# A change to a kernel

A Trainium2 kernel in raw Bass. Each change is traced through the code before it is run; then its result is given, and at the end why.

## The inputs

From the reference program:

~~~python
kernel_name = 'mk_xattn_ffn_d1_seqx_r4_c7e211'
~~~

The reference program's inputs, by name, type and shape:

~~~text
x: float32 [4, 512, 1024]
ctx_4096: float32 [4, 64, 1024]
L0_xattn_Wq: float32 [1536, 1024]
L0_xattn_Wk: float32 [384, 1024]
L0_xattn_Wv: float32 [384, 1024]
L0_xattn_Wo: float32 [1024, 1536]
L0_ffn_w_gate: float32 [2752, 1024]
L0_ffn_w_up: float32 [2752, 1024]
L0_ffn_w_down: float32 [1024, 2752]
~~~

## The kernel

This version passes the check below. Parts that the changes do not touch are left out, as marked.

~~~python
import math
from contextlib import ExitStack
import concourse.bass as bass
from concourse import mybir
ALU = mybir.AluOpType
ACT = mybir.ActivationFunctionType
F32 = mybir.dt.float32
F16 = mybir.dt.float16
BF16 = mybir.dt.bfloat16
AX = mybir.AxisListType
P = 128
B = 4
T = 512
C = 64
S = T + C
D = 1024
KD = D // P
HD = 96
KV = 4
G = 4
H = KV * G
TT = T // P
ST = TT + 1
QC = 3
EPS = 1e-5
W_UP = 2.0 ** 6
O_UP = 2.0 ** 4
SCALE = float(HD) ** -0.5
P_UP = 10
M_UP = P_UP * math.log(2.0) / SCALE
NG = 3
NS = 4
EV = 16
I = 2752
QI = I // B
GU = 11
GU_LAST = 2 * QI - (GU - 1) * P
DN = 2
IC = -(-I // P)
I_LAST = I - (IC - 1) * P
QMAX = 127.0
S_MIN = 1e-8
MAGIC = 1.5 * 2.0 ** 23
TILES = B * TT
UNIT_STEPS = list(range(GU)) + [GU, GU + 2]
TURN_STEPS = [j + 1 for j in UNIT_STEPS[:GU]] + [j + 2 for j in UNIT_STEPS[GU:]]
NUNIT = GU + DN
def unit_shape(n):
    return (P if n < GU - 1 else GU_LAST, D) if n < GU else (P, I)
def unit_banks(n):
    return -(-unit_shape(n)[1] // 1024)
T_STEPS = (12, 13, 15, 16)
Q0_STEP = H + 2
STEPS = H + 3
PRO = [("T", t, h) for t in range(TT) for h in range(2)] + [("Q", 0, c) for c in range(QC)]
NPRO = len(PRO)
def opening():
    kv_uses = [("K", c, h) for c in range(QC) for h in range(2)] + [("V", s) for s in range(ST)]
    maxima = [("M", 0, g, t) for g in range(G) for t in range(ST)]
    uses = kv_uses[:2]
    for i, u in enumerate(kv_uses[2:]):
        after = (1, 1, 1, 1, 5, 5, 5, 1, 0)[i]
        uses += [u] + maxima[:after]
        maxima = maxima[after:]
        if u == ("V", 3):
            uses.append(("MT", 0))
    return uses
def max_uses(j):
    kv, g = j // G, j % G
    if g == 0 or kv + 1 >= KV:
        return []
    maxima = [("M", kv + 1, h, t) for h in range(G) for t in range(ST)]
    if g == 1:
        return list(zip(range(3, 10), maxima[:7]))
    if g == 2:
        return list(zip(range(2, 9), maxima[7:14]))
    return list(zip(range(0, 6), maxima[14:])) + [(7, ("MT", kv + 1))]
def bank_plan():
    uses = opening()
    for j in range(STEPS):
        uses += [u for _, u in max_uses(j)] + extra_uses(j)
    uses += wo_uses(KV - 1)
    return uses
def wo_uses(kv):
    return [("WO", kv, t, h) for h in range(2) for t in range(TT)]
def extra_uses(j):
    kv, g = j // G, j % G
    uses = []
    if g == 0 and kv + 1 < KV:
        uses += [("Q", kv + 1, c) for c in range(QC)]
    if g == 3 and kv in (1, 2):
        uses += wo_uses(kv - 1)
    if j in (H, H + 1):
        uses += wo_uses(KV - 2)[(j - H) * TT:(j - H + 1) * TT]
    uses += [("W", n, i) for n, at_step in enumerate(TURN_STEPS) if at_step == j for i in range(unit_banks(n))]
    if j in T_STEPS:
        uses += [("T", T_STEPS.index(j), h) for h in range(2)]
    if j == Q0_STEP:
        uses += [("Q", 0, c) for c in range(QC)]
    return uses
SPLITS = [("q", 2, 3), ("o", 0, 4), ("q", 3, 7), ("o", 1, 8), ("q", 0, 11), ("o", 2, 13),
          ("o_half", 0, H), ("o_half", 1, H + 1), ("q", 1, H + 2)]
NW0 = 4
HALF = QC * D // 2
def stage_plan():
    plan = []
    for j in range(STEPS):
        plan += [(s[:2], j) for s in SPLITS if s[2] == j]
        plan += [(("w", n), j) for n, at_step in enumerate(UNIT_STEPS) if at_step == j]
    return [p[0] for p in plan], [p[1] for p in plan]
STAGE, STAGE_STEP = stage_plan()
NW = len(STAGE)
assert NW % 2 == 0 and NW0 % 2 == 0
class Kept:
    def __init__(self, nc, ctx):
        def sb(name, shape, dt):
            return ctx.enter_context(nc.sbuf_tensor(name, shape, dt))
        self.ident = sb("ident", [P, P], F32)
        self.ident_b = sb("ident_b", [P, P], BF16)
        self.minus_half = sb("minus_half", [P, TT], F32)
        self.s_w = sb("s_w", [P, B * NUNIT], F32)
        self.w_first = sb("w_first", [P, 4 * QC * D], BF16)
        self.w_first_in = ctx.enter_context(nc.semaphore("w_first_in"))
        self.x2_out = ctx.enter_context(nc.semaphore("x2_out"))
def attention_phase(nc, x, ctxT, wqT, wkT, wvT, woT, w_gu, w_dn, x2, inv_d, gu_q, dn_q, kept):
    uses = bank_plan()
    at = {u: i for i, u in enumerate(uses)}
    NU = len(uses)
    with ExitStack() as ctx:
        def sb(name, shape, dt):
            return ctx.enter_context(nc.sbuf_tensor(name, shape, dt))
        def sem(name):
            return ctx.enter_context(nc.semaphore(name))
        def psum(name, shape, dt):
            return ctx.enter_context(nc.psum_tensor(name, shape, dt))
# ... lines 136 to 153 left out
        q_lo = sb("q_lo", [P, 2, G, T], F16)
        k_hi_all = sb("k_hi", [P, KV * S + C], F16)
        k_lo_all = sb("k_lo", [P, KV * S + C], F16)
        k_hi, k_lo = [k[:, 0:KV * S].rearrange("p (k s) -> p k s", k=KV) for k in (k_hi_all, k_lo_all)]
        v_hi = sb("v_hi", [P, ST, KV, HD + 1], F16)
        v_lo = sb("v_lo", [P, ST, KV, HD], F16)
        p_f = sb("p_f", [P, TT, T], F32)
        p_hi = sb("p_hi", [P, 2, ST, T], F16)
        p_lo = sb("p_lo", [P, TT, T], F16)
        o_hi = sb("o_hi", [P, 2, QC, T], F16)
        o_lo = sb("o_lo", [P, 2, QC, T], F16)
        o_tmp = sb("o_tmp", [P, QC, T], F32)
        o_raw = sb("o_raw", [P, 2, T], F32)
        sum_col = sb("sum_col", [P, TT], F32)
# ... lines 168 to 202 left out
        ev_hi = sem("ev_hi")
        ev_lo = sem("ev_lo")
        ctx_hi = sem("ctx_hi")
        ctx_lo = sem("ctx_lo")
# ... lines 207 to 218 left out
        acc_done = sem("acc_done")
        reader = {"T": ev_lo, "K": ev_lo, "Q": ev_lo, "V": v_done, "M": mx_red, "MT": m_neg, "W": w_copied,
                  "WO": acc_done}
        split_kinds = ("T", "K", "Q")
        def kind_uses(kind):
            same = split_kinds if kind in split_kinds else (kind,)
            return [u for u in uses if u[0] in same]
        place = {u: kind_uses(u[0]).index(u) for u in uses}
        count = {kind: len(kind_uses(kind)) for kind in reader}
        NEV, NACC, NM = count["T"], count["WO"], count["M"]
        block = ctx.enter_context(nc.Block())
        def chances(t):
            return p_f[:, t, :] if t < TT else o_tmp[0:C, 1, :]
        def bank(b, u):
            return ps_g[(PRO.index(u) if b is None else at[u]) % NG]
        def filled(eng, b, u):
            eng.wait_ge(g_done, PRO.index(u) + 1 if b is None else b * NU + (NPRO + at[u] + 1))
        def split_no(b, u):
            return PRO.index(u) + 1 if b is None else b * NEV + (NPRO + place[u] + 1)
        def token_tile(b, t):
            return x_acc[:, t, :] if b is None else xc[:, t % 2, :]
        def tile_no(b, t):
            return t if b is None else b * TT + (TT + t)
        def split_to(kind, k):
            if kind == "q":
                return wq_hi[:], wq_lo[:]
            cols = slice(k * HALF, (k + 1) * HALF) if kind == "o_half" else slice(0, 2 * HALF)
            return wo_hi[:, cols], wo_lo[:, cols]
        def staged(eng, b, n):
            eng.wait_ge(w_in_s[n % 2], (n // 2 + 1) * EV if b is None else b * (NW // 2 * EV) + (
                (NW0 // 2 + n // 2 + 1) * EV))
        def item_no(b, n):
            return n + 1 if b is None else b * NW + (NW0 + n + 1)
        @block.sync
        def _(sp):
            def load_stage(b, n):
                sp.wait_ge(w_out, item_no(b, n - 2))
                kind, k = STAGE[n]
                if kind == "w":
# ... lines 258 to 260 left out
                    sp.dma_start(w_in[0:rows, n % 2, 0:cols], src).then_inc(w_in_s[n % 2], EV)
                elif kind == "o_half":
                    sp.dma_start(w_in[:, n % 2, 0:HALF], woT[KV - 1, :, k * HALF:(k + 1) * HALF]).then_inc(
                        w_in_s[n % 2], EV)
                else:
                    sp.dma_start(w_in[:, n % 2, :], (wqT if kind == "q" else woT)[k]).then_inc(w_in_s[n % 2], EV)
            def store_tile(b, u):
                blocks = -(-unit_shape(u)[1] // P)
                last = ("W", u, unit_banks(u) - 1)
                sp.wait_ge(w_copied, b * count["W"] + (place[last] + 1))
                dst = gu_q[bass.ds(b * GU + u, 1)] if u < GU else dn_q[bass.ds(b * DN + (u - GU), 1)]
                sp.dma_start(dst.rearrange("o p c -> (o p) c"), w_t[:, 0:blocks * P]).then_inc(w_stored, EV)
            def load_tokens(b, t):
                if b is None:
                    if t >= 2:
                        sp.wait_ge(ln_y, t - 1)
                elif t >= 2:
                    filled(sp, b, ("T", t - 2, 1))
                else:
                    sp.wait_ge(g_done, b * NU + NPRO)
                row = t * P if b is None else ((b + 1) % B) * T + t * P
                sp.dma_start(token_tile(b, t), x[bass.ds(row, P), :]).then_inc(x_in[t % 2], EV)
            def sums_to_columns(b, j):
                sp.wait_ge(raw_done, b * H + (j + 2))
                sp.dma_start(sum_col[:], o_raw[HD:HD + 1, j % 2, :]).then_inc(sum_in, EV)
            def inverses_to_all(b, j):
                sp.wait_ge(inv_done, b * H + (j + 1))
                sp.dma_start(inv_d[j], inv_col[:]).then_inc(inv_out, EV)
                sp.wait_ge(inv_out, b * (H * EV) + (j + 1) * EV)
                sp.wait_ge(o_mul, b * H + (j + 2))
                sp.dma_start(inv_sum[0:HD, :], inv_d[j].rearrange("p i -> (p i)").partition_broadcast(HD)).then_inc(
                    inv_in, EV)
# ... lines 293 to 304 left out
            with sp.Fori(0, B) as b:
# ... lines 306 to 308 left out
                for j in range(STEPS):
                    if 2 <= j < STEPS - 1:
                        inverses_to_all(b, j - 2)
                    while loaded < NW and STAGE_STEP[loaded] <= j:
                        load_stage(b, loaded)
                        loaded += 1
# ... lines 315 to 323 left out
                    if 1 <= j <= H:
                        sums_to_columns(b, j - 1)
                    if loaded < NW and STAGE_STEP[loaded] <= j + 2 and loaded - 2 < sum(at <= j for at in STAGE_STEP) - 1:
                        load_stage(b, loaded)
                        loaded += 1
# ... lines 329 to 335 left out
                for h in range(2):
                    sp.wait_ge(acc_done, b * NACC + (NG + place[("WO", KV - 1, TT - 1, h)] + 1))
                    c = slice(h * 512, (h + 1) * 512)
                    sp.dma_start(x2[bass.ds(b * T, T), c].rearrange("(t p) d -> p t d", p=P), x_acc[:, :, c]).then_inc(
# ... lines 340 to 353 left out
            def power(b, t):
                pool.wait_ge(ln_st, tile_no(b, t) * 4 + 4)
                nc.gpsimd.tensor_tensor(rstd[:, t:t + 1], var_eps[:, t:t + 1], minus_half[:, t:t + 1],
                                        ALU.pow).then_inc(ln_pow, 1)
# ... lines 358 to 367 left out
        def _(pe):
            def claim(b, u):
                if b is None:
                    if PRO.index(u) >= NG:
                        pe.wait_ge(ev_lo, PRO.index(u) - NG + 1)
                elif at[u] >= NG:
                    v = uses[at[u] - NG]
                    before = {"WO": NG, "T": NPRO, "K": NPRO, "Q": NPRO}.get(v[0], 0)
                    pe.wait_ge(reader[v[0]], b * count[v[0]] + (place[v] + 1 + before))
                else:
                    pe.wait_ge(acc_done, b * NACC + (NG - (NU - 1 - at[u]) % NG))
                return bank(b, u)
            def three(o, pairs):
                for i, (l_hi, l_lo, r_hi, r_lo) in enumerate(pairs):
                    nc.tensor.matmul(o, l_hi, r_hi, start=(i == 0), stop=False)
                    nc.tensor.matmul(o, l_hi, r_lo, start=False, stop=False)
                    mm = nc.tensor.matmul(o, l_lo, r_hi, start=False, stop=(i == len(pairs) - 1))
                return mm
            def transposes(b, t, h):
                if h == 0:
                    pe.wait_ge(ln_y, tile_no(b, t) + 1)
                o = claim(b, ("T", t, h))
                for i in range(4):
                    c = (4 * h + i) * P
                    mm = nc.tensor.transpose(o[:, i * P:(i + 1) * P], token_tile(b, t)[:, c:c + P], ident[:])
                mm.then_inc(g_done, 1)
            def k_proj(b, q, h):
                o = claim(b, ("K", q, h))[:, 0:S // 2]
                s = slice(h * (S // 2), (h + 1) * (S // 2))
                ws = [slice(c * QC * P + q * P, c * QC * P + (q + 1) * P) for c in range(KD)]
                three(o, [(wk_hi[:, w], wk_lo[:, w], xnT_hi[:, c, s], xnT_lo[:, c, s])
                          for c, w in enumerate(ws)]).then_inc(g_done, 1)
            def v_proj(b, s):
                if s == 0:
                    pe.wait_ge(w_out, 3)
                rows = P if s < TT else C
                o = claim(b, ("V", s))[0:rows, 0:KV * HD]
                t = slice(s * P, s * P + rows)
                ws = [slice(c * KV * HD, (c + 1) * KV * HD) for c in range(KD)]
                three(o, [(xnT_hi[:, c, t], xnT_lo[:, c, t], wv_hi[:, w], wv_lo[:, w])
                          for c, w in enumerate(ws)]).then_inc(g_done, 1)
            def q_proj(b, kv, q):
                if b is None:
                    pe.wait_ge(w_out, 1)
                elif q == 0:
                    pe.wait_ge(w_out, item_no(b, -1 if kv == 1 else STAGE.index(("q", kv))))
                o = claim(b, ("Q", kv, q))
                ws = [slice(c * QC * P + q * P, c * QC * P + (q + 1) * P) for c in range(KD)]
                three(o[:], [(wq_hi[:, w], wq_lo[:, w], xnT_hi[:, c, 0:T], xnT_lo[:, c, 0:T])
                             for c, w in enumerate(ws)]).then_inc(g_done, 1)
            def max_scores(b, kv, g, t):
                if g == 0 and t == 0:
                    pe.wait_ge(ev_lo, split_no(b, ("Q", kv, QC - 1) if kv else ("K", 0, 1)))
                o = claim(b, ("M", kv, g, t))
                if t < TT:
                    mm = nc.tensor.matmul(o[:], q_hi[0:HD, kv % 2, g, t * P:(t + 1) * P], k_hi[0:HD, kv, 0:T],
                                          start=True, stop=True)
                else:
                    for i in range(TT):
                        mm = nc.tensor.matmul(o[:, i * C:(i + 1) * C], q_hi[0:HD, kv % 2, g, i * P:(i + 1) * P],
                                              k_hi[0:HD, kv, T:S], start=True, stop=True)
                mm.then_inc(g_done, 1)
            def max_rows(b, kv):
                o = claim(b, ("MT", kv))
                pe.wait_ge(mx_done, b * KV + (kv + 1))
                for t in range(TT):
                    mm = nc.tensor.transpose(o[0:G, t * P:(t + 1) * P], mx[:, t, :], ident[:])
                mm.then_inc(g_done, 1)
            def score_tile(b, j, t):
                kv, g = j // G, j % G
                if g == 0 and t == 0:
                    pe.wait_ge(m_in, b * (EV * KV) + (kv + 1) * EV)
                i = j * ST + t
                pe.wait_ge(p_done, b * (H * ST) + (i + 1))
                o = ps_s[i % NS][:]
                ks = slice(kv * S + t * P, kv * S + (t + 1) * P)
                nc.tensor.matmul(o, k_hi_all[0:HD + 1, ks], q_hi[0:HD + 1, kv % 2, g, :], start=True, stop=False)
                nc.tensor.matmul(o, k_hi_all[0:HD, ks], q_lo[0:HD, kv % 2, g, :], start=False, stop=False)
                nc.tensor.matmul(o, k_lo_all[0:HD, ks], q_hi[0:HD, kv % 2, g, :], start=False,
                                 stop=True).then_inc(s_done, 1)
            def pv_tile(b, j, t):
                kv = j // G
                if j == 0 and t == 0:
                    pe.wait_ge(v_done, b * ST + ST)
                if t == 0:
                    pe.wait_ge(raw_done, b * H + (j + 1))
# ... lines 454 to 465 left out
            def weight_transposes(b, u, g):
                rows, cols = unit_shape(u)
                o = claim(b, ("W", u, g)).bitcast(BF16)
                if g == 0:
                    pe.wait_ge(w_out, item_no(b, STAGE.index(("w", u))))
                for c in range(8 * g, min(8 * g + 8, -(-cols // P))):
                    w = min(P, cols - c * P)
                    at_c = (c - 8 * g) * P
                    mm = nc.tensor.transpose(o[0:w, at_c:at_c + rows], w_int[0:rows, c * P:c * P + w],
                                             ident_b[0:rows, 0:rows])
                mm.then_inc(g_done, 1)
            def out_proj(b, kv, t, h):
                if t == 0 and h == 0:
                    pe.wait_ge(o_lo_s, b * H + (kv + 1) * G)
                if t == 0 and (h == 0 or kv == KV - 1):
                    pe.wait_ge(w_out, item_no(b, STAGE.index(("o", kv) if kv < KV - 1 else ("o_half", h))))
                o = claim(b, ("WO", kv, t, h))
                ts = slice(t * P, (t + 1) * P)
                ws = [slice(h * HALF + c * 512, h * HALF + (c + 1) * 512) for c in range(QC)]
                three(o[:], [(o_hi[:, kv % 2, c, ts], o_lo[:, kv % 2, c, ts], wo_hi[:, w], wo_lo[:, w])
                             for c, w in enumerate(ws)]).then_inc(g_done, 1)
            step = {"T": transposes, "K": k_proj, "V": v_proj, "Q": q_proj, "M": max_scores, "MT": max_rows,
                    "WO": out_proj, "W": weight_transposes}
            pe.sem_inc(pv_done, 2)
            pe.wait_ge(consts, 4)
            pe.wait_ge(dconsts, 5)
            for u in PRO:
                if u == ("Q", 0, 0):
                    pe.wait_ge(ev_lo, 2 * TT)
                step[u[0]](None, *u[1:])
            pe.wait_ge(ev_lo, NPRO)
            pe.wait_ge(w_out, 2)
            with pe.Fori(0, B) as b:
                pe.wait_ge(ev_lo, b * NEV + NPRO)
                pe.wait_ge(ctx_lo, b + 1)
                for u in opening():
                    step[u[0]](b, *u[1:])
                for j in range(STEPS):
                    tiles = [(score_tile, j, t) for t in range(ST)] if j < H else []
                    tiles += [(pv_tile, j - 1, t) for t in range(ST)] if 1 <= j <= H else []
                    maxima = max_uses(j)
                    for i, (tile, head, t) in enumerate(tiles):
                        tile(b, head, t)
                        for after, u in maxima:
                            if after == i:
                                step[u[0]](b, *u[1:])
                    for u in extra_uses(j):
                        if u == ("Q", 0, 0):
                            pe.wait_ge(ev_lo, split_no(b, ("T", TT - 1, 1)))
                        step[u[0]](b, *u[1:])
                for u in wo_uses(KV - 1):
                    out_proj(b, *u[1:])
        q_pieces = {q: [(q, slice(0, HD), slice(0, HD)), (G - 1, slice(HD, P), slice(32 * q, 32 * q + 32))]
                    for q in range(QC)}
        def head_rows(t_sb, kv, g):
            return t_sb[0:HD, kv % 2, g, :] if g < QC else t_sb[HD:P, kv % 2, :, :]
        def tmp_rows(g):
            return o_tmp[0:HD, 0, :] if g < QC else o_tmp[HD:P, :, :]
        @block.scalar
        def _(act):
            DOWN = 1.0 / W_UP
            def w_split(hi, b, n):
                staged(act, b, n)
                nc.scalar.activation(hi, w_in[:, n % 2, 0:hi.shape[-1]], ACT.Copy, scale=W_UP).then_inc(w_up, 1)
            def query_hi(b, kv, q):
                u = ("Q", kv, q)
                filled(act, b, u)
                for head, rows, dst in q_pieces[q]:
                    ins = nc.scalar.activation(q_hi[dst, kv % 2, head, :], bank(b, u)[rows, :], ACT.Copy, scale=DOWN)
                ins.then_inc(ev_hi, 1)
            def neg_max(b, kv):
                u = ("MT", kv)
                filled(act, b, u)
                if kv:
                    act.wait_ge(m_in, b * (EV * KV) + kv * EV)
                nc.scalar.activation(m_row, bank(b, u)[0:G, :], ACT.Copy, bias=M_UP,
                                     scale=-1.0).then_inc(m_neg, 1)
                act.wait_ge(m_neg, b * KV + (kv + 1))
                nc.scalar.dma_start(q_hi[HD:HD + 1, kv % 2, :, :], m_row).then_inc(m_in, EV)
            def copy_raw(b, j):
                act.wait_ge(pv_done, b * H + (j + 3))
                act.wait_ge(o_mul, b * H + (j + 1))
                nc.scalar.activation(o_raw[0:HD + 1, j % 2, :], ps_o[0:HD + 1, :], ACT.Copy).then_inc(raw_done, 1)
            def lift(b, u):
                rows, cols = unit_shape(u)
                act.wait_ge(w_small, b * (3 * NUNIT) + 3 * (u + 1))
                w = w_in[0:rows, STAGE.index(("w", u)) % 2, 0:cols]
                nc.scalar.activation(w, w, ACT.Copy, bias=MAGIC, scale=w_inv[0:rows, :]).then_inc(w_up, 1)
# ... lines 554 to 568 left out
            def exps(b, j, some):
                if 0 in some:
                    act.wait_ge(pv_done, b * H + (j + 1))
                for t in some:
                    rows = P if t < TT else C
                    i = j * ST + t
                    act.wait_ge(s_done, b * (H * ST) + (i + 1))
                    act.wait_ge(p_split, b * (H * ST) + (i + 1))
                    nc.scalar.activation(chances(t), ps_s[i % NS][0:rows, :], ACT.Exp, scale=SCALE)
                    nc.scalar.activation(p_hi[0:rows, j % 2, t, :], ps_s[i % NS][0:rows, :], ACT.Exp,
                                         scale=SCALE).then_inc(p_done, 1)
            def out_hi(b, j):
                kv, g = j // G, j % G
                act.wait_ge(o_mul, b * H + (j + 3))
                if g == 0 and kv >= 2:
                    filled(act, b, ("WO", kv - 2, TT - 1, 1))
                nc.scalar.activation(head_rows(o_hi, kv, g), tmp_rows(g), ACT.Copy, scale=O_UP / W_UP).then_inc(o_hi_s, 1)
# ... lines 586 to 588 left out
            def tokens_hi(b, t, h):
                u = ("T", t, h)
                filled(act, b, u)
                nc.scalar.activation(xnT_hi[:, 4 * h:4 * h + 4, t * P:(t + 1) * P],
                                     bank(b, u).rearrange("p (k n) -> p k n", k=4), ACT.Copy).then_inc(ev_hi, 1)
            def context_hi(n):
                act.wait_ge(ctx_in_s, n * EV)
                nc.scalar.activation(xnT_hi[:, :, T:S], ctx_in[:], ACT.Copy).then_inc(ctx_hi, 1)
            def keys_hi(b, q, h):
                u = ("K", q, h)
                filled(act, b, u)
                for head, rows, dst in q_pieces[q]:
                    ins = nc.scalar.activation(k_hi[dst, head, h * (S // 2):(h + 1) * (S // 2)],
                                               bank(b, u)[rows, 0:S // 2], ACT.Copy, scale=DOWN)
                ins.then_inc(ev_hi, 1)
            def values(b, s):
                rows = P if s < TT else C
                u = ("V", s)
                filled(act, b, u)
                src = bank(b, u)[0:rows, 0:KV * HD].rearrange("p (k d) -> p k d", k=KV)
                ins = nc.scalar.activation(v_hi[0:rows, s, :, 0:HD], src, ACT.Copy)
                if s == TT:
                    ins = nc.scalar.activation(v_hi[rows:2 * rows, s, :, 0:HD], src, ACT.Copy)
                ins.then_inc(v_up, 1)
            step = {"T": tokens_hi, "K": keys_hi, "V": values, "Q": query_hi, "MT": neg_max, "W": weights_out}
            for u in PRO[:2 * TT]:
                step[u[0]](None, *u[1:])
                if u == ("T", 1, 1):
                    w_split(wq_hi[:], None, 0)
            context_hi(1)
            w_split(wk_hi, None, 1)
            for u in PRO[2 * TT:]:
                step[u[0]](None, *u[1:])
            w_split(wv_hi, None, 2)
            w_split(wq_hi[:], None, 3)
            def split_slices(b, j):
                for kind, k, at_step in SPLITS:
                    if at_step == j:
                        if kind == "o" and k:
                            filled(act, b, ("WO", k - 1, TT - 1, 1))
                        elif kind == "o_half":
                            filled(act, b, ("WO", KV - 2, TT - 1, k))
                        w_split(split_to(kind, k)[0], b, STAGE.index((kind, k)))
            with act.Fori(0, B) as b:
                for u in opening():
                    if u[0] in step:
                        step[u[0]](b, *u[1:])
                for j in range(STEPS):
                    if j < H:
                        exps(b, j, (0, 1))
                    if j - 1 in UNIT_STEPS[:GU]:
                        lift(b, UNIT_STEPS.index(j - 1))
                    if j < H:
                        exps(b, j, (2, 3, 4))
                    if j >= 3 and j < GU + 1:
                        out_hi(b, j - 3)
                    if j - 1 in UNIT_STEPS[GU:]:
                        lift(b, UNIT_STEPS.index(j - 1))
                    if (7, ("MT", j // G + 1)) in max_uses(j):
                        neg_max(b, j // G + 1)
                    if j < H:
                        split_slices(b, j)
                    if j >= GU + 1:
                        out_hi(b, j - 3)
                    if 1 <= j <= H:
                        copy_raw(b, j - 1)
                    for u in extra_uses(j):
                        if u[0] in step:
                            step[u[0]](b, *u[1:])
                    if j == T_STEPS[-1]:
                        context_hi(b + 2)
                    if j >= H:
                        split_slices(b, j)
        @block.vector
        def _(dve):
            DOWN = 1.0 / W_UP
            def w_split(hi, lo, b, n):
                dve.wait_ge(w_up, item_no(b, n))
                nc.vector.scalar_tensor_tensor(lo, w_in[:, n % 2, 0:hi.shape[-1]], W_UP, hi, ALU.mult,
                                               ALU.subtract).then_inc(w_out, 1)
            def low_part(b, u, lo, src, scale, hi):
                dve.wait_ge(ev_hi, split_no(b, u))
                nc.vector.scalar_tensor_tensor(lo, src, scale, hi, ALU.mult, ALU.subtract).then_inc(ev_lo, 1)
            def layernorm(b, t):
                first = tile_no(b, t) * 4
                dve.wait_ge(x_in[t % 2], (t // 2 + 1) * EV if b is None else b * (EV * TT // 2) + (
                    TT // 2 + t // 2 + 1) * EV)
                for h in range(2):
                    nc.vector.bn_stats(stats[:, t, h, :], token_tile(b, t)[:, h * 512:(h + 1) * 512]).then_inc(ln_st, 1)
                dve.wait_ge(ln_st, first + 2)
                dve.nop(nofuse=True)
                nc.vector.bn_aggr(mean_var[:, t, :], stats[:, t, :, :]).then_inc(ln_st, 1)
# ... lines 681 to 685 left out
            def tokens_lo(b, t, h):
                u = ("T", t, h)
                low_part(b, u, xnT_lo[:, 4 * h:4 * h + 4, t * P:(t + 1) * P],
                         bank(b, u).rearrange("p (k n) -> p k n", k=4), 1.0,
                         xnT_hi[:, 4 * h:4 * h + 4, t * P:(t + 1) * P])
            def context_lo(n):
                dve.wait_ge(ctx_hi, n)
                nc.vector.tensor_tensor(xnT_lo[:, :, T:S], ctx_in[:], xnT_hi[:, :, T:S], ALU.subtract).then_inc(
                    ctx_lo, 1)
            def keys_lo(b, q, h):
                s = slice(h * (S // 2), (h + 1) * (S // 2))
                u = ("K", q, h)
                dve.wait_ge(ev_hi, split_no(b, u))
                for head, rows, dst in q_pieces[q]:
                    ins = nc.vector.scalar_tensor_tensor(k_lo[dst, head, s], bank(b, u)[rows, 0:S // 2], DOWN,
                                                         k_hi[dst, head, s], ALU.mult, ALU.subtract)
                ins.then_inc(ev_lo, 1)
            def query_lo(b, kv, q):
                u = ("Q", kv, q)
                dve.wait_ge(ev_hi, split_no(b, u))
                for head, rows, dst in q_pieces[q]:
                    ins = nc.vector.scalar_tensor_tensor(q_lo[dst, kv % 2, head, :], bank(b, u)[rows, :], DOWN,
                                                         q_hi[dst, kv % 2, head, :], ALU.mult, ALU.subtract)
                ins.then_inc(ev_lo, 1)
            def values_lo(b, s):
                rows = P if s < TT else C
                u = ("V", s)
                dve.wait_ge(v_up, b * ST + (s + 1))
                nc.vector.tensor_tensor(v_lo[0:rows, s, :, :],
                                        bank(b, u)[0:rows, 0:KV * HD].rearrange("p (k d) -> p k d", k=KV),
                                        v_hi[0:rows, s, :, 0:HD], ALU.subtract).then_inc(v_done, 1)
            def chances_lo(b, j):
                dve.wait_ge(pv_done, b * H + (j + 2))
                for t in range(ST):
                    rows = P if t < TT else C
                    dst = p_lo[:, t, :] if t < TT else p_hi[rows:2 * rows, j % 2, t, :]
                    dve.wait_ge(p_done, b * (H * ST) + (NS + j * ST + t + 1))
                    nc.vector.tensor_tensor(dst, chances(t), p_hi[0:rows, j % 2, t, :],
                                            ALU.subtract).then_inc(p_split, 1)
            def max_part(b, kv, g, t):
                u = ("M", kv, g, t)
                filled(dve, b, u)
                if t < TT:
                    nc.vector.tensor_reduce(mx_parts[:, t, g, 0:1], bank(b, u)[:], AX.X, ALU.max).then_inc(mx_red, 1)
                else:
                    nc.vector.tensor_reduce(mx_parts[:, :, g, 1], bank(b, u)[:, 0:TT * C].rearrange(
                        "p (t c) -> p t c", t=TT), AX.X, ALU.max).then_inc(mx_red, 1)
                if t == TT and g == G - 1:
                    dve.wait_ge(mx_red, b * NM + (place[u] + 1))
                    nc.vector.tensor_reduce(mx[:], mx_parts[:], AX.X, ALU.max).then_inc(mx_done, 1)
            def invert(b, j):
                dve.wait_ge(sum_in, b * (H * EV) + (j + 1) * EV)
                nc.vector.reciprocal(inv_col[:], sum_col[:]).then_inc(inv_done, 1)
            def normalise(b, j):
                dve.wait_ge(inv_in, b * (H * EV) + (j + 1) * EV)
                if j:
                    dve.wait_ge(o_lo_s, b * H + j)
                if j % G < QC:
                    ins = nc.vector.tensor_tensor(tmp_rows(j % G), o_raw[0:HD, j % 2, :], inv_sum[0:HD, :], ALU.mult)
                else:
                    for c in range(QC):
                        r = slice(32 * c, 32 * c + 32)
                        ins = nc.vector.tensor_tensor(o_tmp[HD:P, c, :], o_raw[r, j % 2, :], inv_sum[r, :], ALU.mult)
                ins.then_inc(o_mul, 1)
# ... lines 750 to 763 left out
            def round_off(b, u):
                rows, cols = unit_shape(u)
                n = STAGE.index(("w", u))
                dve.wait_ge(w_up, item_no(b, n))
                nc.vector.tensor_scalar(w_int[0:rows, 0:cols], w_in[0:rows, n % 2, 0:cols], MAGIC, None,
                                        ALU.subtract).then_inc(w_out, 1)
            def out_lo(b, j):
                kv, g = j // G, j % G
                dve.wait_ge(o_hi_s, b * H + (j + 1))
                nc.vector.scalar_tensor_tensor(head_rows(o_lo, kv, g), tmp_rows(g), O_UP / W_UP, head_rows(o_hi, kv, g),
                                               ALU.mult, ALU.subtract).then_inc(o_lo_s, 1)
            def add_out(b, kv, t, h):
                u = ("WO", kv, t, h)
                filled(dve, b, u)
                if kv == 0 and t == 0 and h == 0:
                    dve.wait_ge(acc_in, b * EV + EV)
                if kv:
                    dve.wait_ge(acc_done, b * NACC + (NG + place[("WO", kv - 1, t, h)] + 1))
                xs = x_acc[:, t, h * 512:(h + 1) * 512]
                nc.vector.scalar_tensor_tensor(xs, bank(b, u)[:], 1.0 / (W_UP * O_UP), xs, ALU.mult,
                                               ALU.add).then_inc(acc_done, 1)
            nc.vector.memset(k_hi_all[HD:P, 0:KV * S], 1.0).then_inc(dconsts, 1)
            nc.vector.memset(k_hi_all[:, KV * S:], 0.0).then_inc(dconsts, 1)
            nc.vector.memset(k_lo_all[:, KV * S:], 0.0).then_inc(dconsts, 1)
            nc.vector.memset(v_hi[:, :, :, HD:HD + 1], 1.0).then_inc(dconsts, 1)
            nc.vector.memset(v_lo[C:P, TT, :, :], 0.0).then_inc(dconsts, 1)
            nc.vector.memset(w_t[:].bitcast(F32), 0.0).then_inc(dconsts, 1)
            nc.vector.memset(s_now[:], 1.0).then_inc(dconsts, 1)
            dve.sem_inc(o_mul, 2)
            dve.sem_inc(p_split, ST)
            dve.sem_inc(acc_done, NG)
            dve.sem_inc(s_kept, 1)
            step = {"T": tokens_lo, "K": keys_lo, "V": values_lo, "Q": query_lo, "M": max_part, "WO": add_out}
            layernorm(None, 0)
            layernorm(None, 1)
            for t in range(TT):
                for h in range(2):
                    tokens_lo(None, t, h)
                if t == 1:
                    w_split(wq_hi[:], wq_lo[:], None, 0)
                if t + 2 < TT:
                    layernorm(None, t + 2)
            context_lo(1)
            w_split(wk_hi, wk_lo, None, 1)
            for u in PRO[2 * TT:]:
                step[u[0]](None, *u[1:])
            w_split(wv_hi, wv_lo, None, 2)
            w_split(wq_hi[:], wq_lo[:], None, 3)
            def split_slices(b, j):
                for kind, k, at_step in SPLITS:
                    if at_step == j:
                        w_split(*split_to(kind, k), b, STAGE.index((kind, k)))
            with dve.Fori(0, B) as b:
                for u in opening():
                    if u[0] in step:
                        step[u[0]](b, *u[1:])
                for j in range(STEPS):
                    maxima = [u for _, u in max_uses(j) if u[0] == "M"]
                    early = 4 if j % G == G - 1 else 0
                    for u in maxima[:early]:
                        max_part(b, *u[1:])
                    if j >= 3:
                        normalise(b, j - 3)
                    if 2 <= j <= H:
                        invert(b, j - 2)
                    if j in T_STEPS:
                        layernorm(b, T_STEPS.index(j))
                    mid = len(maxima) if early else 4
                    for u in maxima[early:mid]:
                        max_part(b, *u[1:])
                    if j - 1 in UNIT_STEPS[:GU]:
                        round_off(b, UNIT_STEPS.index(j - 1))
                    if j >= 3:
                        out_lo(b, j - 3)
                    for u in maxima[mid:]:
                        max_part(b, *u[1:])
                    if j - 1 in UNIT_STEPS[GU:]:
                        round_off(b, UNIT_STEPS.index(j - 1))
                    if j < H:
                        chances_lo(b, j)
                    projects = j + 1 not in T_STEPS and any(u[0] == "WO" for u in extra_uses(j))
                    if not projects and j < STEPS - 1:
                        split_slices(b, j)
                    if j == H:
                        invert(b, H - 1)
                    for u in extra_uses(j):
                        if u[0] in step:
                            step[u[0]](b, *u[1:])
                    if j in UNIT_STEPS:
                        tile_scale(b, UNIT_STEPS.index(j))
                    if j == T_STEPS[-1]:
                        context_lo(b + 2)
                    if projects and j < STEPS - 1:
                        split_slices(b, j)
                for u in wo_uses(KV - 1):
                    add_out(b, *u[1:])
                dve.wait_ge(w_small, b * (3 * NUNIT) + 3 * NUNIT)
                nc.vector.tensor_copy(s_w[:, bass.ds(b * NUNIT, NUNIT)], s_now[:]).then_inc(s_kept, 1)
                split_slices(b, STEPS - 1)
def ffn_phase(nc, x2, gu_q, dn_q, kept, out):
    NR = 4
    QU = 3
    NUSE = QU * B
    TAIL = QI - 512
    with ExitStack() as ctx:
        def sb(name, shape, dt):
            return ctx.enter_context(nc.sbuf_tensor(name, shape, dt))
        def sem(name):
            return ctx.enter_context(nc.semaphore(name))
        def psum(name, shape, dt):
            return ctx.enter_context(nc.psum_tensor(name, shape, dt))
# ... lines 875 to 929 left out
        NX = 9
        NH = 18
        NT = 4
        block = ctx.enter_context(nc.Block())
        NBC = (B * GU + B * DN) // 4
        def scale_unit(i):
            if i < B * GU:
                return i % GU, i // GU, P if i % GU < GU - 1 else GU_LAST
            return GU + (i - B * GU) % DN, (i - B * GU) // DN, P
        def gates_read(t, q, i):
            return t * NUSE + (NR + q * QU + (1 if i == 0 else 3))
        @block.sync
        def _(sp):
            def ln_tile(t):
                sp.wait_ge(x_q, t + 1)
                sp.dma_start(x_ln[:], x2[bass.ds(t * P, P), :]).then_inc(ln_in, EV)
            def res_tile(t):
                sp.wait_ge(out_s, t * EV + EV)
                sp.dma_start(x_res[:], x2[bass.ds(t * P, P), :]).then_inc(res_in, EV)
            def store(t):
                sp.wait_ge(r_done, t * 2 + 4)
                sp.dma_start(out[bass.ds(t * P, P), :], x_res[:]).then_inc(out_s, EV)
# ... lines 952 to 971 left out
        def _(pool):
            def power(t):
                pool.wait_ge(x_small, t * NX + 4)
                nc.gpsimd.tensor_tensor(rstd[:], var_eps[:], minus_half[:, 0:1], ALU.pow).then_inc(x_pow, 1)
            power(0)
            power(1)
            with pool.Fori(0, TILES - 2) as t:
                power(t + 2)
        @block.tensor
        def _(pe):
            def bank_t(n, parity):
                pe.wait_ge(t_read, n + 1)
                return ps_t[parity]
            def x_transposes(t, n, parity):
                o = bank_t(n, parity)
                pe.wait_ge(x_q, t + 2)
                for c in range(KD):
                    mm = nc.tensor.transpose(o[:, c * P:(c + 1) * P], x_int[:, c * P:(c + 1) * P], ident[:])
                mm.then_inc(t_done, 1)
            def gates(t, n_t, n_h=None, first=False):
                pe.wait_ge(t_read, n_t)
                for q in range(B):
                    if first:
                        pe.wait_ge(gu_in[q], EV)
                    for i in range(QU):
# ... lines 997 to 1003 left out
                        mm.then_inc(gu_done, 1)
                    if n_h is not None and q < 3:
                        h_transposes(t - 1, n_h, q)
            def h_transposes(t, n, g, parity=0):
                if g == 0:
                    pe.wait_ge(h_q, t + 1)
                o = bank_t(n + g, (parity + g) % 2)
                for c in range(8 * g, min(8 * g + 8, IC)):
                    w = min(P, I - c * P)
                    mm = nc.tensor.transpose(o[0:w, (c % 8) * P:(c % 8 + 1) * P], h_int[:, c * P:c * P + w], ident[:])
                mm.then_inc(t_done, 1)
            def down(t, n, first=False):
# ... lines 1016 to 1018 left out
                for h in range(2):
                    pe.wait_ge(d_read, t * 2 + (h + 1))
                    for c in range(IC):
                        if h == 0 and c % 8 == 0:
                            pe.wait_ge(t_read, n + c // 8 + 3)
                        rows = P if c < IC - 1 else I_LAST
# ... lines 1025 to 1040 left out
            def step(t, first=False):
                gates(t + 1, t * NT + 4, t * NT + 2)
                x_transposes(t + 2, t * NT + 5, 1)
                down(t, t * NT + 2, first)
# ... lines 1045 to 1054 left out
        def _(act):
            def silu(t, q, i):
                w = 512 if i == 0 else TAIL
                act.wait_ge(gu_read, gates_read(t, q, i))
                g = g_sb[:, i, 0:w]
                nc.scalar.activation(g, g, ACT.Silu, scale=sx[:, 0:1]).then_inc(silu_done, 1)
            def x_copy(n, parity):
                act.wait_ge(t_done, n + 1)
                nc.scalar.activation(xT[:], ps_t[parity][:].rearrange("p (k r) -> p k r", k=KD), ACT.Copy).then_inc(
                    t_read, 1)
            def h_copy(n, g, parity=0):
                act.wait_ge(t_done, n + g + 1)
                src = ps_t[(parity + g) % 2]
                full = 8 if g < 2 else IC - 17
                ins = nc.scalar.activation(hT[:, 8 * g:8 * g + full, :],
                                           src[:, 0:full * P].rearrange("p (k r) -> p k r", k=full), ACT.Copy)
                if g == 2:
                    ins = nc.scalar.activation(hT[0:I_LAST, IC - 1, :], src[0:I_LAST, full * P:(full + 1) * P],
                                               ACT.Copy)
                ins.then_inc(t_read, 1)
            act.sem_inc(t_read, 2)
            for g in range(NBC):
                act.wait_ge(bc_done, g + 1)
                if 4 * g < B * GU:
                    i = 0
                    while i < 4:
                        n = 1
                        while scale_unit(4 * g + i)[2] == P and i + n < 4 and scale_unit(4 * g + i + n)[2] == P:
                            n += 1
                        rows = scale_unit(4 * g + i)[2]
# ... lines 1085 to 1091 left out
            def gates(t, n_h=None):
                for q in range(B):
                    for i in range(2):
                        silu(t, q, i)
                    if n_h is not None and q < 3:
                        h_copy(n_h, q)
# ... lines 1098 to 1109 left out
            def x_stats(t):
                s = t * NX
                dve.wait_ge(ln_in, t * EV + EV)
                for h in range(2):
                    nc.vector.bn_stats(stats[:, h, :], x_ln[:, h * 512:(h + 1) * 512]).then_inc(x_small, 1)
                dve.wait_ge(x_small, s + 2)
                dve.nop(nofuse=True)
                nc.vector.bn_aggr(mean_var[:], stats[:]).then_inc(x_small, 1)
                dve.wait_ge(x_small, s + 3)
                nc.vector.tensor_scalar(var_eps[:], mean_var[:, 1:2], EPS, None, ALU.add).then_inc(x_small, 1)
            def x_norm(t):
                s = t * NX
                dve.wait_ge(x_pow, t + 1)
                nc.vector.tensor_scalar(x_ln[:], x_ln[:], mean_var[:, 0:1], rstd[:], ALU.subtract,
                                        ALU.mult).then_inc(x_small, 1)
                dve.wait_ge(x_small, s + 5)
                nc.vector.tensor_reduce(x_max[:], x_ln[:], AX.X, ALU.max, apply_absolute_value=True).then_inc(x_small, 1)
                dve.wait_ge(x_small, s + 6)
                nc.vector.tensor_scalar(sx_next[:], x_max[:], 1.0 / QMAX, S_MIN, ALU.mult, ALU.max).then_inc(x_small, 1)
                dve.wait_ge(x_small, s + 7)
                nc.vector.reciprocal(x_inv[:], sx_next[:]).then_inc(x_small, 1)
            def x_quant(t, turned=None):
                s = t * NX
                dve.wait_ge(x_small, s + 8)
                nc.vector.tensor_scalar(x_ln[:], x_ln[:], x_inv[:], MAGIC, ALU.mult, ALU.add).then_inc(x_small, 1)
                dve.wait_ge(x_small, s + 9)
                if turned is not None:
                    dve.wait_ge(t_done, turned)
                nc.vector.tensor_scalar(x_int[:], x_ln[:], MAGIC, None, ALU.subtract).then_inc(x_q, 1)
# ... lines 1139 to 1154 left out
            def scales(q, u, nu):
                return s_gu[:, q * GU + u:q * GU + u + nu, :].rearrange("p u c -> p (u c)")
            def product(t, q, i):
                w = 512 if i == 0 else TAIL
                dve.wait_ge(silu_done, t * (2 * B) + (q * 2 + i + 1))
                dve.wait_ge(gu_read, t * NUSE + (NR + q * QU + 2 + i))
                nc.vector.tensor_tensor(h_sb[:, q * QI + i * 512:q * QI + i * 512 + w], g_sb[:, i, 0:w],
                                        u_sb[:, i, 0:w], ALU.mult).then_inc(h_small, 1)
            def quarter_max(t, q):
                dve.wait_ge(h_small, t * NH + (3 * q + 2))
                nc.vector.tensor_reduce(h_max4[:, q:q + 1], h_sb[:, q * QI:(q + 1) * QI], AX.X, ALU.max,
                                        apply_absolute_value=True).then_inc(h_small, 1)
# ... lines 1167 to 1198 left out
            def next_x_scale():
                nc.vector.tensor_copy(sx[:], sx_next[:]).then_inc(sx_set, 1)
            def next_h_scale():
                nc.vector.tensor_copy(sh[:], sh_next[:]).then_inc(sh_set, 1)
            def result(t):
                dve.wait_ge(sh_set, t + 1)
                for h in range(2):
                    c = slice(h * 512, (h + 1) * 512)
                    dve.wait_ge(d_done, t * 2 + (h + 1))
                    nc.vector.scalar_tensor_tensor(u_sb[:, h, :], ps_d[h][:], sh[:], s_dn[:, c], ALU.mult,
                                                   ALU.mult).then_inc(d_read, 1)
                    if h == 0:
                        dve.wait_ge(res_in, t * EV + EV)
                    dve.wait_ge(d_read, t * 2 + (h + 3))
                    nc.vector.tensor_tensor(x_res[:, c], u_sb[:, h, :], x_res[:, c], ALU.add).then_inc(r_done, 1)
# ... lines 1214 to 1238 left out
def kernel_program(nc, x, ctxT, wqT, wkT, wvT, woT, w_gu, w_dn, out):
    x2 = nc.dram_tensor("x2", [B * T, D], F32).ap()
    gu_q = nc.dram_tensor("gu_q", [B * GU, P, KD * P], BF16).ap()
    dn_q = nc.dram_tensor("dn_q", [B * DN, P, IC * P], BF16).ap()
    inv_d = nc.dram_tensor("inv_d", [H, P, TT], F32).ap()
    with ExitStack() as ctx:
        kept = Kept(nc, ctx)
        attention_phase(nc, x, ctxT, wqT, wkT, wvT, woT, w_gu, w_dn, x2, inv_d, gu_q, dn_q, kept)
        ffn_phase(nc, x2, gu_q, dn_q, kept, out)
def kernel(**inputs):
# ... lines 1249 to 1272 left out
    args = [nc.dram_tensor(k, v.shape, _mybir.dt.float32, kind="ExternalInput").ap() for k, v in arrays.items()]
    o = nc.dram_tensor("out", [B * T, D], _mybir.dt.float32, kind="ExternalOutput").ap()
# ... lines 1275 to 1278 left out
~~~

## The check

Each version is built for the chip and then run in the instruction-level simulator with its race detector on. The run must end, and the outputs must be finite and agree with the reference within bounds. A version can fail by a data race, a semaphore race, a deadlock, NaN or inf, wrong values, a read of memory that it has not written, or a refusal by the build. The simulator fills memory that was never written with NaN and refuses most reads of bytes that still belong to an earlier tile.

## Change 1, to the kernel above

~~~diff
--- before.py
+++ after.py
@@ -71,10 +71,10 @@
         return []
     maxima = [("M", kv + 1, h, t) for h in range(G) for t in range(ST)]
     if g == 1:
-        return list(zip(range(3, 10), maxima[:7]))
+        return list(zip(range(5, 10), maxima[:5]))
     if g == 2:
-        return list(zip(range(2, 9), maxima[7:14]))
-    return list(zip(range(0, 6), maxima[14:])) + [(7, ("MT", kv + 1))]
+        return list(zip(range(1, 9), maxima[5:13]))
+    return list(zip(range(0, 7), maxima[13:])) + [(8, ("MT", kv + 1))]
 def bank_plan():
     uses = opening()
     for j in range(STEPS):
@@ -86,10 +86,10 @@
 def extra_uses(j):
     kv, g = j // G, j % G
     uses = []
-    if g == 0 and kv + 1 < KV:
-        uses += [("Q", kv + 1, c) for c in range(QC)]
-    if g == 3 and kv in (1, 2):
-        uses += wo_uses(kv - 1)
+    if g < 2 and kv + 1 < KV:
+        uses += [("Q", kv + 1, c) for c in ((0, 1), (2,))[g]]
+    if g > 1 and kv in (1, 2):
+        uses += (wo_uses(kv - 1)[:3], wo_uses(kv - 1)[3:])[g - 2]
     if j in (H, H + 1):
         uses += wo_uses(KV - 2)[(j - H) * TT:(j - H + 1) * TT]
     uses += [("W", n, i) for n, at_step in enumerate(TURN_STEPS) if at_step == j for i in range(unit_banks(n))]
@@ -819,7 +819,7 @@
                         step[u[0]](b, *u[1:])
                 for j in range(STEPS):
                     maxima = [u for _, u in max_uses(j) if u[0] == "M"]
-                    early = 4 if j % G == G - 1 else 0
+                    early = 3 if j % G == G - 1 else 0
                     for u in maxima[:early]:
                         max_part(b, *u[1:])
                     if j >= 3:
~~~

### Trace

1. The diff, hunk by hunk.
   - `max_uses`, g == 1: five maxima after tiles 5..9, where there were seven after 3..9. Touches the `ps_g` order, `q_hi`, `k_hi`, `g_done`, `mx_red`.
   - `max_uses`, g == 2: `maxima[5:13]` after tiles 1..8.
   - `max_uses`, g == 3: `maxima[13:]` after tiles 0..6, and ("MT", kv+1) now carries position 8, where it carried 7.
   - `extra_uses`, Q: pieces 0 and 1 stay at g == 0, piece 2 moves to g == 1. Touches `wq_hi`, `wq_lo`, `q_hi`, `q_lo`, `ev_hi`, `ev_lo`.
   - `extra_uses`, WO: for kv 1 and 2, three uses at g == 2 and five at g == 3. Touches `o_hi`, `o_lo`, `wo_hi`, `wo_lo`, `acc_done`.
   - Vector loop: `early` goes from 4 to 3.

2. Counts of the split lists. `maxima` has G * ST = 20 entries. g == 1 takes 5 (`range(5, 10)` has 5), g == 2 takes 13 - 5 = 8 (`range(1, 9)` has 8), g == 3 takes 7 (`range(0, 7)` has 7). The sum is 20, so `zip` drops nothing. The Q pieces are 2 + 1 = 3 and the WO uses are 3 + 5 = 8, so `count` keeps its totals. Every use appears once in the plan, so `at[u]` and `place[u]` exist for each. The Python side builds the plan without a missing key. No buffer grows.

3. Order of issue at step j = 0, b = 0. The tensor loop runs five `score_tile` calls (no `pv_tile` as j < 1), and `max_uses(0)` is empty. Then `extra_uses(0)` gives ("Q", 1, 0) and ("Q", 1, 1). `q_proj` for q == 0 waits `item_no(b, -1)` = 0 + 4 - 1 + 1 = 4 on `w_out`. That is the fourth prologue split, `w_split(wq_hi[:], wq_lo[:], None, 3)`. It is reachable. Each piece is drained by `query_hi` and `query_lo`, which take the same `extra_uses(0)` list.

4. Step j = 1, the first trip with maxima. kv = 0, g = 1. `tiles` holds five `score_tile` and five `pv_tile` entries, indices 0..9. At i = 5 the pair (5, ("M", 1, 0, 0)) is met inside the tile loop. `max_scores(b, 1, 0, 0)` begins with:
   `if g == 0 and t == 0: pe.wait_ge(ev_lo, split_no(b, ("Q", kv, QC - 1) if kv else ("K", 0, 1)))`
   With kv = 1 the awaited use is ("Q", 1, 2). Where is ("Q", 1, 2) issued now? It is in `extra_uses(1)`, through `((0, 1), (2,))[1]`, and the tensor loop runs `for u in extra_uses(j)` after the whole tile loop. The wait therefore stands in front of the matmuls that it needs.

5. Can another increment lift `ev_lo` that high? The numbers: NPRO = 8 T + 3 Q = 11. The split kinds in plan order are six K uses in the opening (places 0..5), then ("Q", 1, 0) at 6, ("Q", 1, 1) at 7, ("Q", 1, 2) at 8. `split_no(0, ("Q", 1, 2))` = 0 + 11 + 8 + 1 = 20. Before it, `ev_lo` gets 11 in the prologue, 6 from `keys_lo` and 2 from `query_lo`, total 19. The printed increments of `ev_lo` are in `low_part`, `keys_lo` and `query_lo`, one per use. The prologue's own `pe.wait_ge(ev_lo, NPRO)` agrees with 11 and no extra head start. The twentieth needs `query_lo(b, 1, 2)`, which waits `ev_hi` at 20, which comes from `query_hi(b, 1, 2)`, which waits `filled`, meaning `g_done` from `q_proj(b, 1, 2)`. That matmul lies behind the blocked wait on the tensor queue. The cycle is closed: tensor waits vector, vector waits scalar, scalar waits tensor.

6. Does the tensor queue have a way round the wait? The Trainium skill allows the tensor engine to pull weight loads ahead, but matmuls stay in program order, and a semaphore wait on the sequencer holds what follows. Nothing of `q_proj` passes. The engine stays at value 19 against 20 in the first trip of the `Fori`.

7. The hunk for MT. The scalar loop has `if (7, ("MT", j // G + 1)) in max_uses(j): neg_max(b, j // G + 1)`. For j = 3 `max_uses(3)` now ends with (8, ("MT", 1)), so the membership test is false for every j. The scalar `for u in extra_uses(j)` does not carry MT either. Only ("MT", 0) in the opening still gets a `neg_max`. Then `m_in` stays at 16 in b = 0, while `score_tile` at j = 4, t = 0 waits `(kv + 1) * EV` = 32. This is a second permanent wait, and the next claim of that bank via `reader["MT"]` = `m_neg` would wait also. It sits later than j = 1, so step 4 is met first.

8. Could a race come before the stall? Up to j = 1, i = 5, the order of claims differs only in that ("Q", 1, 2) has left j = 0. Opening claims are unchanged. Claim of ("Q", 1, 0) waits the reader of the use three places back in the new `uses`, computed from the same plan, so its bank is drained. `query_hi` for kv = 1 writes `q_hi[..., 1, ...]`, while `score_tile` reads index 0; no overlap. The `wq` slices are rewritten at step 3 (`("q", 2, 3)`), beyond the stall. In the first trip `claim` for the first three opening uses rests on `acc_done`, whose offset uses NU, unchanged in total. No unordered pair appears.

9. The WO hunk. At j = 6, `out_proj(b, 0, 0, 0)` waits `o_lo_s` at 4, given by `out_lo(b, 3)` on the vector engine at step 6, ahead of its extras. `w_out` for ("o", 0) comes from step 4. That would be reachable. `projects` becomes true at j = 6, where no `SPLITS` entry sits. At j = 7 the split of ("q", 3) still follows the five WO uses. This hunk shows no fault by itself.

10. The `early` hunk. At j = 3 the vector engine reads three maxima before `normalise(b, 0)`, and the tensor engine emits those after tiles 0, 1, 2, so fewer are demanded ahead of the rest. It only moves a wait later in program order and keeps plan order. No fault shows, and the stall comes before this step in any case.

11. Left-out lines: `pv_tile`, `load_stage`, `tile_scale`, `weights_out` are partly unseen, but none of them stands between the printed wait and the printed `q_proj` order. The verdict rests on printed lines.

12. Weighing. The first fault is the wait on `ev_lo` for 20 at b = 0, j = 1, which the tensor engine itself must enable later. It holds on every schedule. The second is the dropped `neg_max`, also a permanent wait, at j = 4. No earlier race, missing write or refused operand was found. The forecast is that the run stops with the engines waiting on each other.

Verdict before the run: it deadlocks (chance of passing: 2 in 100).

### Result

The version deadlocked.

~~~text
DeadlockException: Deadlock detected!
simulate(): machine quiescent with 7 timeline(s) still parked — deadlock:
  Core 0: PE waits for DVE, DVE waits for PE.
  The program has branches, so an instruction said to be still to come may never run.
  Core 0: PE is stuck at I-1357 (EventSemaphore, just before kernel.py:423): ev_lo (Sem127) is 19 and must be >= 20. DVE I-4477 (TensorScalarPtr, kernel.py:700) adds 1 on each pass of its loop, and DVE is stuck in that loop at I-4670; 25 more instructions would add to it.
  Core 0: DVE is stuck at I-4670 (TensorReduce, kernel.py:729): g_done (Sem119) is 45 and must be >= 46. PE I-858 (Matmult, kernel.py:384) adds 1 on each pass of its loop, and PE is stuck in that loop at I-1357; 163 more instructions would add to it.
  Core 0: SP is stuck at I-99 (DMACopy, kernel.py:285): raw_done (Sem125) is 1 and must be >= 2. ACT I-3537 (Activation, kernel.py:548) would add 1, but comes 1 instruction after I-3536, where ACT is stuck; 15 more instructions would add to it.
  Core 0: ACT is stuck at I-3536 (EventSemaphore, just before kernel.py:548): pv_done (Sem124) is 2 and must be >= 3. PE I-1388 (Matmult, kernel.py:464) would add 1, but comes 18 instructions after I-1357, where PE is stuck; 15 more instructions would add to it.
  Core 0: PL is stuck at I-660 (TensorTensor, kernel.py:356): ln_st (Sem116) is 16 and must be >= 20. DVE I-5588 (BNStats, kernel.py:677) would add 1, but comes 459 instructions after I-4670, where DVE is stuck; 15 more instructions would add to it.
~~~

## Trying a fix

Steps 4 and 5 hold: PE's `ev_lo` 19 against 20 is their wait for ("Q", 1, 2). Head 0 reads only piece 0, so each head should await its own piece, head 3 the last. Step 7's position 8 needs the scalar loop's match.

~~~diff
--- before.py
+++ after.py
@@ -417,6 +417,6 @@
                              for c, w in enumerate(ws)]).then_inc(g_done, 1)
             def max_scores(b, kv, g, t):
-                if g == 0 and t == 0:
-                    pe.wait_ge(ev_lo, split_no(b, ("Q", kv, QC - 1) if kv else ("K", 0, 1)))
+                if t == 0 and (kv or g == 0):
+                    pe.wait_ge(ev_lo, split_no(b, ("Q", kv, min(g, QC - 1)) if kv else ("K", 0, 1)))
                 o = claim(b, ("M", kv, g, t))
                 if t < TT:
@@ -645,5 +645,5 @@
                     if j - 1 in UNIT_STEPS[GU:]:
                         lift(b, UNIT_STEPS.index(j - 1))
-                    if (7, ("MT", j // G + 1)) in max_uses(j):
+                    if (8, ("MT", j // G + 1)) in max_uses(j):
                         neg_max(b, j // G + 1)
                     if j < H:
~~~

At j = 1 only head 0's maxima run, and for the head's own wait in `max_scores` `ev_lo` at 18 suffices. Pieces 1 and 2 are split before heads 1 to 3 start at j = 2, and `neg_max` runs again at j = 3. No count or buffer changes. The main risk is the WO uses moved to j = 6: `add_out` there waits `acc_in`, whose load stands in left-out lines; a load at step 7 or later would deadlock. A pass is more likely than not. Chance of passing: 77 in 100.

The patched version passed the check.

The run confirms that the two hunks together end the deadlock with the whole change kept (not run on a chip). It proves neither hunk alone, and no run had shown the `neg_max` fault.

The patch cures: each wait asks for the last piece that its head reads. Head 3 reads rows of all three pieces, so its wait repeats head 2's. It gives up nothing.

"heads 1 to 3 start at j = 2" is false: head 3 starts at j = 3. The `acc_in` risk was a guess at left-out lines.

## Why change 1 failed

A wait must not stand ahead, on its own queue, of the work that satisfies it; the code and the message give this rule. Before the change, all three pieces were issued at j = 0, ahead of every maximum that waited on them.

The Trainium skill's page on debugging hangs lists unsatisfiable semaphore waits as a cause, so a chip would hang too (not run).

The trace in hindsight. The forecast was right; steps 4 and 5 decided it.
Step 5: "vector waits scalar" is false of the stall. The vector engine waits on the tensor engine, at `max_part`, before it reaches `query_lo`; the scalar engine is parked aside in `copy_raw`.
Step 8: "differs only in that" is false. By tile 5 the passing kernel had issued three maxima (after 3, 4, 5); this version only comes to its first there, and stalls before its matmul.
Step 11: "none of them stands between" is false. `pv_tile` calls for tiles 6 to 9 lie between the wait and `q_proj`, though they do not alter the cycle.
Step 7's second fault is real by the code, but no run showed it alone; the patched version tests for 8 and lacks it.

To carry over. When a producer is moved to a later step of an in-order queue, find every wait that cannot be met without it and check that none stands ahead of it on that queue; when a position in a plan tuple changes, find every literal membership test for the old tuple.
